# A change to a kernel

A Trainium2 kernel in raw Bass. Each change is traced through the code before it is run; then its result is given, and at the end why.

## The inputs

From the reference program:

~~~python
kernel_name = 'mk_gnn_resnorm_d4_gnn_r16_e3bad9'
~~~

The reference program's inputs, by name, type and shape:

~~~text
x: float32 [3125, 256]
src: int32 [100000]
dst: int32 [100000]
edge_type_8: int32 [100000]
edge_weight: float32 [100000]
edge_weight_n2: float32 [100000]
L0_gnn_gamma: float32 [256]
L0_gnn_beta: float32 [256]
L0_gnn_W_in: float32 [256, 256]
L0_gnn_b_in: float32 [256]
L0_gnn_W_out: float32 [256, 256]
L0_gnn_b_out: float32 [256]
L0_gnn_W_x2i: float32 [512, 512]
L0_gnn_b_x2i: float32 [512]
L0_gnn_W_h2h: float32 [256, 512]
L1_gnn_basis: float32 [4, 256, 256]
L1_gnn_w_comp: float32 [8, 4]
L1_gnn_bias: float32 [256]
L2_gnn_W: float32 [256, 256]
L2_gnn_b_lin: float32 [256]
L2_gnn_att: float32 [4, 128]
L2_gnn_b_conv: float32 [256]
L3_gnn_weight: float32 [8, 256, 256]
L3_gnn_bias: float32 [256]
~~~

## The kernel

This version passes the check below. Parts that the changes do not touch are left out, as marked.

~~~python
from contextlib import ExitStack
import numpy as np
import concourse.bass as bass
from concourse import mybir
F32 = mybir.dt.float32
BF16 = mybir.dt.bfloat16
I32 = mybir.dt.int32
I16 = mybir.dt.int16
ALU = mybir.AluOpType
ACT = mybir.ActivationFunctionType
AX = mybir.AxisListType
P = 128
N = 3125
E = 100000
D = 256
R = 8
NB = 4
H = 4
DH = D // H
T = -(-N // P)
NP = T * P
# ... lines 22 to 24 left out
GRP = 4
RING = 4
BODY = GRP * RING
EC = -(-E // (P * BODY)) * BODY
EH = EC // 2
EARLY = 7 * BODY
GRAIN = (2, 1)
CHUNKS = tuple(-(-(-(-E // (P * grain)) + T) * grain // GRP) * GRP for grain in GRAIN)
CH = CHUNKS[0]
GROUPS = CH // GRP
# ... lines 35 to 39 left out
RW = 8
W_ROW = D + 4
SEG = DH + 3
# ... lines 43 to 46 left out
SRING = 6
# ... lines 48 to 52 left out
        self.eng, self.sem, self.n, self.base, self.k = eng, sem, 0, None, 0
# ... lines 54 to 77 left out
    def sb(self, name, shape, dt=F32):
        return self.ctx.enter_context(self.nc.sbuf_tensor(f"{self.tag}_{name}", shape, dt))
    def ps(self, name, shape, dt=F32):
        return self.ctx.enter_context(self.nc.psum_tensor(f"{self.tag}_{name}", shape, dt))
    def sem(self, name):
        self.sems.append(self.nc.alloc_semaphore(f"{self.tag}_{name}"))
        return self.sems[-1]
class Shared:
    pass
def make_constants(nc, g):
    with ExitStack() as ctx:
        m = Mem(nc, ctx, "const")
        made = m.sem("made")
        nums = m.sb("nums", [P, P], I32)
        own_num = m.sb("own_num", [P, 1], I32)
        chunk_nums = m.sb("chunk_nums", [P, CHP], I32)
        block = ctx.enter_context(nc.Block())
        @block.gpsimd
        def _(pool):
            nc.gpsimd.iota(nums[:], [[1, P]], base=0, channel_multiplier=0).then_inc(made, 1)
            nc.gpsimd.iota(own_num[:], [[0, 1]], base=0, channel_multiplier=1).then_inc(made, 1)
            nc.gpsimd.iota(chunk_nums[:], [[P, CHP]], base=0, channel_multiplier=0).then_inc(made, 1)
            nc.gpsimd.memset(g.ident[:], 0.0).then_inc(made, 1)
            nc.gpsimd.memset(g.earlier[:], 1.0).then_inc(made, 1)
            nc.gpsimd.memset(g.ones_b[:], 1.0)
            nc.gpsimd.memset(g.ones_f[:], 1.0)
            pool.wait_ge(made, 5)
            nc.gpsimd.tensor_copy(g.iota[:], nums[:])
            nc.gpsimd.tensor_copy(g.chunk_start[:], chunk_nums[:])
            nc.gpsimd.tensor_copy(g.own[:], own_num[:])
            nc.gpsimd.affine_select(out=g.ident[:], in_=g.ident[:], compare_op=ALU.not_equal, fill=1.0,
                                    base=0, pattern=[[-1, P]], channel_multiplier=1).then_inc(made, 1)
            pool.wait_ge(made, 6)
            nc.gpsimd.tensor_copy(g.ident_b[:], g.ident[:])
            nc.gpsimd.affine_select(out=g.earlier[:], in_=g.earlier[:], compare_op=ALU.is_gt, fill=0.0,
                                    base=0, pattern=[[1, P]], channel_multiplier=-1)
def sort_edges(nc, g, a, rec_dram, h_dram, rows_dram, gate_dram):
    src, dst, etype, w_in, w_out = (a[n] for n in ("src", "dst", "edge_type_8", "edge_weight", "edge_weight_n2"))
    rows_at = rows_dram.ap().rearrange("(p c) w -> p c w", c=ROWC)
    with ExitStack() as ctx:
# ... lines 118 to 122 left out
        rec = g.acc[:].rearrange("p t d -> p (t d)")[:, 0:EC * RW].rearrange("p (c w) -> p c w", w=RW)
# ... lines 124 to 170 left out
        landed = [m.sem(f"landed_{r}") for r in range(RING)]
        numbered, tail_cleared, holes_cleared, ended, widened, holes_placed = (m.sem(n) for n in (
# ... lines 173 to 176 left out
        x_in, masked, summed, squared, h_ready, h_out = (m.sem(n) for n in (
# ... lines 178 to 186 left out
        unit = later[0:1, 5 * D - 4:5 * D - 1]
# ... lines 188 to 193 left out
        block = ctx.enter_context(nc.Block())
# ... lines 195 to 489 left out
        def _(act):
            def stage(at, r):
                s = slice(r * GRP, (r + 1) * GRP)
                nc.scalar.copy(ring_place[:, s], place[:, bass.ds(at, GRP)])
                nc.scalar.copy(ring_rec[:, s, :], rec[:, bass.ds(at, GRP), :]).then_inc(staged, 1)
            def turn_of(i):
                for r in range(RING):
                    act.wait_ge(landed[r], i * (16 * GRP))
# ... lines 498 to 510 left out
        def _(pool):
            nc.gpsimd.iota(spare_i[:], [[0, 1]], base=P * (CHP + 2), channel_multiplier=2 * P).then_inc(numbered, 1)
            nc.gpsimd.iota(early[:, 7 * EC:7 * EC + TRASHES * -(-CHP // TRASHES)].bitcast(I32),
                           [[0, -(-CHP // TRASHES)], [1, TRASHES]], base=CHP,
                           channel_multiplier=ROWC).then_inc(numbered, 1)
# ... lines 516 to 533 left out
            with pool.Fori(0, steps) as i:
                for r in range(RING):
                    pool.wait_ge(staged, i * RING + (r + 1))
                    pool.sem_inc(tick, 1)
                    for j in range(r * GRP, (r + 1) * GRP):
                        pool.indirect_dma_start(rec_dram.ap(), bass.IndirectOffsetOnAxis(
                            ap=ring_place[:, j:j + 1], axis=0), ring_rec[:, j, :], None).then_inc(landed[r], 16)
def hole_columns(nc, hole_at, first, count):
    return nc.values_load_multi_w_load_instructions(
        hole_at[0:1, first:first + count], engines=[mybir.EngineType.SP], min_val=0, max_val=ROWC - GRAIN[1],
        skip_runtime_bounds_check_because="ends of buckets, or the spare columns behind them")[1]
def spread_rows(nc, g, rec_dram, rows_dram):
    FIRST_COLS = SRING * BODY
    with ExitStack() as ctx:
        m = Mem(nc, ctx, "spread")
        rows = m.sb("rows", [P, SRING * GRP, W_ROW])
# ... lines 550 to 553 left out
        p_t = m.ps("p_t", [P, 2, 2 * GRP, P], BF16)
# ... lines 555 to 557 left out
        landed = [m.sem(f"landed_{r}") for r in range(SRING)]
        first_in, rest_in = m.sem("first_in"), m.sem("rest_in")
        block = ctx.enter_context(nc.Block())
# ... lines 561 to 572 left out
        def _(sp):
            sp.dma_start(g.rec[0][:, 0:FIRST_COLS, :], rec_at[:, 0:FIRST_COLS, :]).then_inc(first_in, 16)
            sp.dma_start(g.rec[0][:, FIRST_COLS:CHP, :], rec_at[:, FIRST_COLS:CHP, :]).then_inc(rest_in, 16)
            for r in range(SRING):
                sp.wait_ge(landed[r], 16 * GRP * ((total - r + SRING - 1) // SRING))
        @block.scalar
        def _(act):
            def stage(i, r):
                if beyond(i, r):
                    return
                if not (isinstance(i, int) and i * STURN + r < SRING):
                    act.wait_ge(landed[r % SRING], i * (16 * GRP * (STURN // SRING)) + 16 * GRP * (r // SRING))
# ... lines 585 to 588 left out
                nc.scalar.copy(ring_end[:, slot(r), :], g.rec[0][:, bass.ds(at, GRP), :]).then_inc(staged, 1)
            def back_of(i, r):
# ... lines 591 to 594 left out
                nc.scalar.copy(hot_t[:, r % 4, :, :], p_t[:, r % 2, 0:GRP, :]).then_inc(back, 1)
# ... lines 596 to 665 left out
        def _(pool):
            def turn_of(i, count):
                for r in range(count):
                    pool.wait_ge(row_made, i * STURN + (r + 4))
                    for j in range(slot(r).start, slot(r).stop):
# ... lines 671 to 687 stand in the diff
        out_sums = m.ps("out_sums", [P, 4, 512])
# ... lines 689 to 708 stand in the diff
                nc.scalar.copy(ring_row[:, slot(n)], g.rec[0][:, n * GRP:(n + 1) * GRP, 0])
                nc.scalar.copy(ring_end[:, slot(n), :], g.rec[0][:, n * GRP:(n + 1) * GRP, 2:4]).then_inc(staged, 1)
            def keep(n):
                act.wait_ge(streamed[n % RING], n // RING * 16 + 16)
                nc.scalar.copy(g.rec[1][:, n * GRP:(n + 1) * GRP, :], out_rows[:, slot(n), D + 1:D + 3]).then_inc(kept, 1)
                for q in range(GRP):
                    last = nc.scalar.activation(far[:, n % 2, q, :], g.iota[:, 0:P], ACT.Abs, scale=-1.0,
                                                bias=out_rows[:, n % RING * GRP + q, D + 2:D + 3])
                last.then_inc(far_made, 1)
                act.wait_ge(far_made, n + 1)
                if n >= RING:
                    act.wait_ge(out_summed, n - RING + 1)
                nc.scalar.activation(out_hot[:, slot(n), :], far[:, n % 2, :, :], ACT.Relu, scale=-1.0,
# ... lines 722 to 727 stand in the diff
                act.wait_ge(summed, n - RING + 1)
                stage(n)
                if n < OUT_GROUPS:
# ... lines 731 to 744 stand in the diff
                    pe.wait_ge(out_hot_ready, n + 1)
                    for q in range(GRP):
                        j, unit, of = n % RING * GRP + q, n * PER[1] + q // GRAIN[1], q % GRAIN[1]
                        if of == 0 and unit >= 4:
                            pe.wait_ge(out_added, unit - 3)
                        last = nc.tensor.matmul(out_sums[:, unit % 4, 0:width], out_hot[:, j, :],
# ... lines 751 to 762 stand in the diff
        def _(dve):
            tiles = [[], []]
            def build(n):
                dve.wait_ge(staged, n + 1)
                for j in range(slot(n).start, slot(n).stop):
                    last = nc.vector.tensor_scalar(hot[:, j, :], g.iota[:, 0:P], ring_end[:, j, 0:1],
                                                   ring_end[:, j, 1:2], ALU.is_equal, ALU.mult)
                last.then_inc(hot_ready, 1)
            def target(k, acc, unit):
                if unit % 16 == 0:
                    tiles[k][:] = tiles_of(nc, mybir.EngineType.DVE, g, k, unit)
                return acc[:, bass.ds(tiles[k][unit % 16], 1), 0:width].rearrange("p t d -> p (t d)")
            def add_out(n):
                dve.wait_ge(out_summed, n + 1)
                for unit in range(n * PER[1], (n + 1) * PER[1]):
# ... lines 778 to 780 left out
                    nc.vector.tensor_tensor(at, out_sums[:, unit % 4, 0:width], at, ALU.add).then_inc(out_added, 1)
            def add_in(n):
                dve.wait_ge(summed, n + 1)
                for unit in range(n * PER[0], (n + 1) * PER[0]):
# ... lines 785 to 787 left out
                    nc.vector.tensor_tensor(at, sums[:, unit % 4, 0:width], at, ALU.add).then_inc(added, 1)
            build(0)
            build(1)
            for n in range(GROUPS):
                if n < OUT_GROUPS:
                    add_out(n)
                if n + 2 < GROUPS:
                    build(n + 2)
                add_in(n)
            dve.wait_ge(added, GROUPS * PER[0])
            dve.wait_ge(out_added, OUT_GROUPS * PER[1])
def aggregate(nc, g, tag, k, table, words, word, end, acc):
    width = words
# ... lines 801 to 806 stand in the diff
        hot = m.sb("hot", [P, body, P])
# ... lines 808 to 813 stand in the diff
        added = m.sem("added")
        landed = [m.sem(f"landed_{r}") for r in range(ring)]
# ... lines 816 to 821 stand in the diff
                if n >= ring:
# ... lines 823 to 845 stand in the diff
        def _(dve):
            def build(n):
                dve.wait_ge(staged, n + 1)
                for j in range(slot(n).start, slot(n).stop):
                    last = nc.vector.tensor_scalar(hot[:, j, :], g.iota[:, 0:P], ring_end[:, j:j + 1], None,
# ... lines 851 to 855 left out
            for n in range(groups):
                if n + ahead < groups:
                    build(n + ahead)
                dve.wait_ge(summed, n + 1)
                for unit in range(n * per, (n + 1) * per):
# ... lines 861 to 865 left out
                    nc.vector.tensor_tensor(at, sums[:, unit % slots, 0:width], at, ALU.add).then_inc(added, 1)
# ... lines 867 to 911 left out
def tiles_of(nc, engine, g, k, unit):
    return nc.values_load_multi_w_load_instructions(
        g.unit_tile[k][0:1, unit:min(unit + 16, CHUNKS[k] // GRAIN[k])], engines=[engine], min_val=0, max_val=T,
        skip_runtime_bounds_check_because="sort_edges counts them up from 0 and cuts them off at T")[1]
# ... lines 916 to 935 left out
def gated_update(nc, g, a, mixer, gate_dram):
    with ExitStack() as ctx:
# ... lines 938 to 941 left out
        turned = m.sb("turned", [P, 2, 4, P])
# ... lines 943 to 947 left out
        p_t = m.ps("p_t", [P, 2, 4, P])
# ... lines 949 to 953 left out
        block = ctx.enter_context(nc.Block())
        @block.sync
        def _(sp):
            sp.dma_start(w_all[:], gate_dram[0].ap().rearrange("(s p) i -> p s i", p=P)).then_inc(loaded, 16)
            sp.dma_start(b_all[:], gate_dram[1].ap()).then_inc(loaded, 16)
            for t in range(4):
                sp.dma_start(from_h[:, t % 4, :], gate_dram[2].ap()[t * P:(t + 1) * P, :]).then_inc(h_in[t % 4], 16)
            for n in range(P // R):
                sp.dma_start(mixer.comp[n * R:(n + 1) * R, :], a["L1_gnn_w_comp"]).then_inc(mixer.comp_in, 16)
            sp.dma_start(mixer.w[:, 0, :, :], a["L1_gnn_basis"].rearrange("b i o -> (b i) o")
                         .rearrange("(r p) o -> p r o", p=P)).then_inc(mixer.loaded, 16)
            for t in range(4, T):
                sp.wait_ge(acted, t - 3)
                sp.dma_start(from_h[:, t % 4, :], gate_dram[2].ap()[t * P:(t + 1) * P, :]).then_inc(h_in[t % 4], 16)
            sp.wait_ge(mixer.loaded, 16)
            sp.wait_ge(mixer.made, 6)
        @block.gpsimd
        def _(pool):
            pool.wait_ge(mixer.comp_in, 16 * (P // R))
            for s in range(2):
                nc.gpsimd.tensor_copy(mixer.mix[:, s, :].rearrange("p (j b) -> p j b", b=NB),
                                      mixer.comp[:].unsqueeze(1).broadcast_to([P, P // NB, NB])
                                      ).then_inc(mixer.made, 1)
            pool.wait_ge(mixer.made, 2)
            for s in range(2):
                v = mixer.mix[:, s, :].rearrange("p (j b) -> p j b", b=NB)
                nc.gpsimd.affine_select(out=v, in_=v, compare_op=ALU.is_ge, fill=0.0, base=P * s,
                                        pattern=[[-R, P // NB], [0, NB]], channel_multiplier=1).then_inc(mixer.made, 1)
            pool.wait_ge(mixer.made, 4)
            for s in range(2):
                v = mixer.mix[:, s, :].rearrange("p (j b) -> p j b", b=NB)
                nc.gpsimd.affine_select(out=v, in_=v, compare_op=ALU.is_ge, fill=0.0, base=R - 1 - P * s,
                                        pattern=[[R, P // NB], [0, NB]], channel_multiplier=-1).then_inc(mixer.made, 1)
        @block.tensor
        def _(pe):
            def transposes(t):
# ... lines 990 to 997 left out
                nc.tensor.transpose(p_s[0:3, t % 2, 0:P], sides[:, t, :], g.ident[:]).then_inc(side_turn, 1)
# ... lines 999 to 1012 left out
        def _(act):
            def back_of(t):
                act.wait_ge(turn, t + 1)
                if t >= 2:
                    act.wait_ge(gates, t - 1)
                nc.scalar.copy(turned[:, t % 2, :, :], p_t[:, t % 2, :, :]).then_inc(back, 1)
            back_of(0)
            for t in range(T):
                if t + 1 < T:
                    back_of(t + 1)
                act.wait_ge(joined, t + 1)
                if t >= 2:
                    act.wait_ge(done, t - 1)
                nc.scalar.activation(gate[:, t % 2, 0, :], from_h[:, t % 4, 0:D], ACT.Tanh, scale=0.5)
                nc.scalar.activation(gate[:, t % 2, 1, :], from_h[:, t % 4, D:2 * D], ACT.Tanh).then_inc(acted, 1)
            roots.root(act, ln.root[:], g.ln_rstd[:])
        @block.vector
        def _(dve):
# ... lines 1031 to 1046 left out
            def update(t):
                x, new, part = g.x[:, t, :], gate[:, t % 2, 1, :], gate[:, t % 2, 0, :]
# ... lines 1049 to 1073 left out
def relation_tables(nc, g, a, tag, t_dram, bias_ap, mixer=None):
    parts = 1 if mixer else 2
    with ExitStack() as ctx:
# ... lines 1077 to 1079 left out
        turned = m.sb("turned", [P, 2, 2, P])
        mixed = m.sb("mixed", [P, 2, P])
        table = m.sb("table", [P, 2, R, D])
        p_t = m.ps("p_t", [P, 2, 4, P])
# ... lines 1084 to 1087 left out
        stored = [m.sem(f"stored_{q}") for q in range(2)]
        block = ctx.enter_context(nc.Block())
        @block.sync
        def _(sp):
            sp.dma_start(bias[:], row_of_all(bias_ap)).then_inc(bias_in, 16)
            if not mixer:
                for s in range(2):
                    sp.dma_start(w[:, s, :, :], a["L3_gnn_weight"][:, s * P:(s + 1) * P, :]
                                 .rearrange("r p o -> p r o")).then_inc(loaded, 16)
            for t in range(T):
                sp.wait_ge(low_out, t + 2)
                sp.wait_ge(high_out, t + 2)
                sp.dma_start(t_dram.ap()[t * P * R:(t + 1) * P * R, :].rearrange("(p r) d -> p (r d)", r=R),
                             table[:, t % 2, :, :].rearrange("p r d -> p (r d)")).then_inc(stored[t % 2], 16)
            sp.wait_ge(stored[0], 16 * (T // 2 + 1))
            sp.wait_ge(stored[1], 16 * (T // 2))
# ... lines 1104 to 1145 left out
        def _(act):
            def back_of(t):
                act.wait_ge(turn, t + 1)
                if t >= 2:
                    if mixer:
                        act.wait_ge(mixing, t - 1)
                    else:
                        act.wait_ge(product, 2 * (t - 1))
                nc.scalar.copy(turned[:, t % 2, :, :], p_t[:, t % 2, 0:2, :]).then_inc(back, 1)
            act.sem_inc(low_out, 1)
            back_of(0)
            for t in range(T):
                if t + 1 < T:
                    back_of(t + 1)
                act.wait_ge(product, t * 2 + 1)
                if t >= 2:
                    act.wait_ge(stored[t % 2], 16 * (t // 2))
                nc.scalar.copy(table[:, t % 2, 0:4, :], p_o[:, 0:2, :, :].rearrange("p a b d -> p (a b) d")
                               ).then_inc(low_out, 1)
# ... lines 1165 to 1189 left out
def relu_update(nc, g, tag, out=None):
    groups = ((0, 8), (8, 15), (15, 20), (20, T - 1)) if out is not None else ()
    tail = LAST // 16 * 16
    with ExitStack() as ctx:
        m = Mem(nc, ctx, tag)
        vec, normed, stored = m.sem("vec"), m.sem("normed"), m.sem("stored")
        roots, ln = Roots(nc, m), NormTiles(m)
        block = ctx.enter_context(nc.Block())
        @block.scalar
        def _(act):
            roots.root(act, ln.root[:], g.ln_rstd[:])
        @block.sync
        def _(sp):
            for lo, hi in groups:
                sp.wait_ge(normed, hi)
                sp.dma_start(out[lo * P:hi * P, :].rearrange("(t p) d -> p t d", p=P), g.x[:, lo:hi, :]
                             ).then_inc(stored, 16)
            if groups:
                sp.wait_ge(normed, T)
                sp.dma_start(out[(T - 1) * P:(T - 1) * P + tail, :], g.x[0:tail, T - 1, :]).then_inc(stored, 16)
                sp.dma_start(out[(T - 1) * P + tail:N, :], g.x[tail:LAST, T - 1, :]).then_inc(stored, 16)
                sp.wait_ge(stored, 16 * (len(groups) + 2))
        @block.vector
        def _(dve):
            c = Count(dve, vec)
            v = Vector(nc, dve, c, roots)
            def add(t):
                c.step(nc.vector.scalar_tensor_tensor(g.x[:, t, :], g.acc[:, t, 0:D], 0.0, g.x[:, t, :],
                                                      ALU.max, ALU.add))
            add(0)
            for t in range(T):
                if t + 1 < T:
                    add(t + 1)
                c.wait(1 if t + 1 < T else 0)
                c.step(nc.vector.bn_stats(ln.stats[:, t, :], g.x[:, t, :]))
            c.wait()
            norm_scales(g, ln, v)
            for t in range(T):
                normal_tile(nc, g, t).then_inc(normed, 1)
            dve.wait_ge(normed, T)
# ... lines 1230 to 1257 left out
def hyperbolic_prepare(nc, g, a, msg_dram):
    EXT = 1 + 2 * H * H
    OUT = D + EXT
    GROUPS = ((0, 4), (4, 8), (8, 12), (12, 16), (16, 20), (20, T))
    with ExitStack() as ctx:
# ... lines 1263 to 1269 left out
        turned = m.sb("turned", [P, 2, 2, P])
# ... lines 1271 to 1275 left out
        p_t = m.ps("p_t", [P, 2, 4, P])
# ... lines 1277 to 1288 left out
        block = ctx.enter_context(nc.Block())
# ... lines 1290 to 1300 left out
        def _(sp):
# ... lines 1302 to 1313 left out
            def send(run):
                if run[0] == "whole":
                    _, lo, hi, h = run
                    for q in range(H):
                        first = lo * P * H + q - h * N
# ... lines 1319 to 1323 left out
                first = (t * P + p_lo) * H + q_lo - h * N
# ... lines 1325 to 1337 left out
        def _(pool):
            nc.gpsimd.memset(cols[:], 0.0).then_inc(cleared, 1)
            nc.gpsimd.memset(mask[:], 1.0).then_inc(masked, 1)
            pool.wait_ge(masked, 1)
            v = mask[:].rearrange("p t (q h) -> p t q h", h=H)
            nc.gpsimd.affine_select(out=v, in_=v, compare_op=ALU.is_ge, fill=0.0, base=0,
                                    pattern=[[P * H, T], [1, H], [-N, H]], channel_multiplier=H).then_inc(masked, 1)
            pool.wait_ge(masked, 2)
            nc.gpsimd.affine_select(out=v, in_=v, compare_op=ALU.is_ge, fill=0.0, base=N - 1,
                                    pattern=[[-P * H, T], [-1, H], [N, H]], channel_multiplier=-H).then_inc(masked, 1)
# ... lines 1348 to 1382 left out
        def _(act):
# ... lines 1384 to 1394 left out
            def back_of(t):
# ... lines 1396 to 1398 left out
                nc.scalar.copy(turned[:, t % 2, :, :], p_t[:, t % 2, 0:2, :]).then_inc(back, 1)
# ... lines 1400 to 1446 left out
        def _(dve):
# ... lines 1448 to 1573 left out
            v.tt(Y[:, :, :, DH], sel[:, :, H:2 * H], over_features(S["c"], H), ALU.mult)
            v.tt(left[:], Y[:, :, :, DH], Y_half[:, :, :, 2 * DH + 1], ALU.subtract)
            c.step(nc.vector.tensor_copy(Y_half[:, :, :, 2 * DH + 4], left_half[:, :, :, 1]))
            c.step(nc.vector.tensor_tensor(Y_half[:, :, :, 2 * DH + 5], left[:], left_half[:, :, :, 1], ALU.subtract))
            c.step(nc.vector.tensor_tensor(Y[:, :, :, DH + 1], sel[:, :, 0:H], over_features(S["c"], H), ALU.mult))
            c.wait()
            dve.sem_inc(scored, 1)
            for t in range(T):
                if by_dve(t):
# ... lines 1583 to 1596 stand in the diff
        short = m.ps("short", [P, GRP, H, P])
        minus_local = m.sb("minus_local", [P, CHP])
        best = m.sb("best", [P, T, H])
        tmp = m.sb("tmp", [P, T, H])
        rest = m.sb("rest", [P, (T + 1) * 2 * H])
        p_t = m.ps("p_t", [P, 2, H, P])
        p_l = m.ps("p_l", [P, STRIPS, P])
        local_of = m.sb("local_of", [P, STRIPS, P], BF16)
        local_turn, local_made, local_out = (m.sem(n) for n in ("local_turn", "local_made", "local_out"))
# ... lines 1606 to 1618 stand in the diff
                sp.dma_start(g.scores[:, 0:T - 1, h, :], msg_dram.ap()[0:(T - 1) * P, at].rearrange(
                    "(t p) w -> p t w", p=P)).then_inc(scores_in, 16)
                sp.dma_start(g.scores[0:tail, T - 1, h, :], msg_dram.ap()[(T - 1) * P:(T - 1) * P + tail, at]
                             ).then_inc(scores_in, 16)
                sp.dma_start(g.scores[tail:LAST, T - 1, h, :], msg_dram.ap()[(T - 1) * P + tail:N, at]
                             ).then_inc(scores_in, 16)
            sp.wait_ge(local_made, 3)
            sp.dma_start(local_dram.ap()[0:(STRIPS - 1) * P, :].rearrange("(k c) e -> c k e", c=P),
# ... lines 1627 to 1638 stand in the diff
            def stage(at, r):
                nc.scalar.copy(ring_row[:, r * GRP:(r + 1) * GRP],
                               g.rec[0][:, bass.ds(at, GRP), 0]).then_inc(staged, 1)
            act.wait_ge(placed, 1)
            def distance(at, r):
                for q in range(GRP):
                    last = nc.scalar.activation(away[:, r * GRP + q, :], g.iota[:, 0:P], ACT.Abs, scale=STEP,
# ... lines 1646 to 1663 stand in the diff
            nc.scalar.copy(local_of[0:LEFT, STRIPS - 1, :], p_l[0:LEFT, STRIPS - 1, :]).then_inc(local_made, 1)
            for n in range(RING, GROUPS):
                i, r = divmod(n, RING)
                refill(i, r)
                if r == RING - 1 and i <= T + 1:
                    nc.scalar.activation(g.acc[:, i - 1, :], g.iota[:, 0:1].broadcast_to([P, D + H]), ACT.Copy, scale=0.0)
            for n in range(GROUPS - RING, GROUPS):
                keep_scores(n // RING, n % RING)
# ... lines 1672 to 1683 stand in the diff
            last.then_inc(local_turn, 1)
            pe.wait_ge(placed, 1)
# ... lines 1686 to 1703 stand in the diff
                    last = nc.tensor.transpose(p_t[:, t % 2, h, :], high[:, t, h, :], g.ident[:])
                last.then_inc(turn, 1)
        @block.vector
        def _(dve):
# ... lines 1708 to 1711 left out
            nc.vector.tensor_scalar(minus_local[:], g.rec[0][:, :, 2], -STEP, None, ALU.mult).then_inc(placed, 1)
            v.did(nc.vector.memset(g.big[:, 0:(T + 1) * H * P], -STEP))
            for c in range(CH):
                unit = c // GRAIN[0]
                if unit % 16 == 0 and c % GRAIN[0] == 0:
                    tiles = tiles_of(nc, mybir.EngineType.DVE, g, 0, unit)
                dve.wait_ge(scored, c + 1)
# ... lines 1719 to 1724 left out
            for t in range(T):
                dve.wait_ge(turn, t + 1)
                nc.vector.tensor_reduce(best[:, t, :], p_t[:, t % 2, :, :], AX.X, ALU.max).then_inc(reduced, 1)
# ... lines 1728 to 1743 left out
def attend(nc, g, kept_dram, local_dram, msg_dram):
# ... lines 1745 to 1747 left out
    PER = GRP // GRAIN[0]
    SLOTS = 4 if GRAIN[0] == 2 else 6
    WIDE = RING * GRP
    SETS = -(-GROUPS // RING)
    FETCHED = 6
    with ExitStack() as ctx:
        m = Mem(nc, ctx, "att")
        rows = g.big[:, T * D:T * D + FETCHED * GRP * H * SEG].rearrange("p (c w) -> p c w", w=H * SEG)
# ... lines 1756 to 1759 left out
        hot = m.sb("hot", [P, RING, GRP - 1, P])
# ... lines 1761 to 1763 left out
        sums = m.ps("sums", [P, SLOTS, 512])
        p_s = m.ps("p_s", [P, 2, 512])
        (shared, hot_ready, first_ready, turned_ready, looked, alphas, exps, ready, summed, added, vec) = (
            m.sem(n) for n in ("shared", "hot_ready", "first_ready", "turned_ready", "looked", "alphas", "exps", "ready",
                               "summed", "added", "vec"))
        landed = [m.sem(f"landed_{r}") for r in range(FETCHED)]
        local_in = [m.sem(f"local_in_{u}") for u in range(2)]
        own_in, emptied = m.sem("own_in"), m.sem("emptied")
        block = ctx.enter_context(nc.Block())
        def held(u):
            return min(WIDE, CH - u * WIDE)
        kept_at = kept_dram.ap().rearrange("(p c) w -> p c w", c=CH)
        local_at = local_dram.ap().rearrange("c e -> (c e)")
        @block.sync
        def _(sp):
            def stream(n):
                s = n % FETCHED * GRP
                sp.dma_start(rows[:, s:s + GRP, :], kept_at[:, n * GRP:(n + 1) * GRP, :]
                             ).then_inc(landed[n % FETCHED], 16)
# ... lines 1783 to 1807 left out
            for h in range(H):
                at, of = slice(h * SEG, h * SEG + DH), slice(h * DH, (h + 1) * DH)
# ... lines 1810 to 1813 left out
                sp.dma_start(g.y[tail:LAST, T - 1, of], msg_dram.ap()[(T - 1) * P + tail:N, at]).then_inc(own_in, 16)
# ... lines 1815 to 1817 left out
        def _(pool):
            for n in range(GROUPS):
                pool.wait_ge(summed, n + 1)
                for q in range(1, GRP):
                    last = nc.gpsimd.tensor_scalar(hot[:, n % RING, q - 1, :], g.iota[:],
                                                   g.rec[0][:, n * GRP + q, 2:3], None, ALU.is_equal)
                last.then_inc(hot_ready, 1)
        @block.scalar
        def _(act):
            def expose(n):
                at = n % RING * GRP
                of = n % RING * GRP
                act.wait_ge(alphas, n // RING + 1)
                act.wait_ge(summed, n + 1)
# ... lines 1832 to 1834 left out
            for n in range(GROUPS):
# ... lines 1836 to 1838 left out
                act.wait_ge(landed[n % FETCHED], 16 * (n // FETCHED + 1))
# ... lines 1840 to 1847 left out
        def _(pe):
# ... lines 1849 to 1866 left out
            pe.sem_inc(summed, RING)
# ... lines 1868 to 1870 left out
            for n in range(GROUPS):
# ... lines 1872 to 1875 left out
                for q in range(GRP):
                    c, unit, of = n % RING * GRP + q, n * PER + q // GRAIN[0], q % GRAIN[0]
# ... lines 1878 to 1882 left out
                last.then_inc(summed, 1)
# ... lines 1884 to 1959 left out
def finish_and_tables(nc, g, a, o_dram, t_dram, bias_ap):
# ... lines 1961 to 1963 left out
    with ExitStack() as ctx:
# ... lines 1965 to 1973 left out
        turned = m.sb("turned", [P, 2, 2, P])
        table = m.sb("table", [P, 2, R, D])
        p_t = m.ps("p_t", [P, 2, 4, P])
# ... lines 1977 to 1984 left out
        stored = [m.sem(f"stored_{q}") for q in range(2)]
        block = ctx.enter_context(nc.Block())
# ... lines 1987 to 1990 left out
        def _(sp):
# ... lines 1992 to 1999 left out
            def fetch(h):
                lo, hi = upto[h - 1] if h else 0, upto[h]
                sp.wait_ge(head_out[h], 48)
                sp.dma_start(o[:, lo:hi, :], o_dram.ap()[lo * P:hi * P, :].rearrange("(t p) d -> p t d", p=P)
                             ).then_inc(out_in[h], 16)
# ... lines 2005 to 2027 left out
        def _(pool):
            pool.wait_ge(divided, H)
            pool.wait_ge(bias_in, 16)
            nc.gpsimd.memset(g.acc[:, T, :], 0.0)
            for t in range(T):
                last = nc.gpsimd.tensor_copy(g.acc[:, t, 0:D], bias[:])
            last.then_inc(refilled, 1)
# ... lines 2035 to 2213 left out
def build(nc, a, out):
    dram = lambda name, shape: nc.dram_tensor(name, shape, F32)
    h_dram = dram("batch_normed", (NP, D))
# ... lines 2217 to 2220 left out
    msg_dram, kept_dram = dram("messages", (N, H * SEG)), dram("kept_rows", (P * CH, H * SEG))
# ... lines 2222 to 2227 left out
        g.ident = m.sb("ident", [P, P])
# ... lines 2229 to 2233 left out
        g.rec = [m.sb("rec_0", [P, CHP, RW]), m.sb("rec_1", [P, CHP, 2])]
# ... lines 2235 to 2243 left out
        g.big = m.sb("big", [P, (T + 1) * H * P])
# ... lines 2245 to 2279 left out
~~~

## The check

Each version is built for the chip and then run in the instruction-level simulator with its race detector on. The run must end, and the outputs must be finite and agree with the reference within bounds. A version can fail by a data race, a semaphore race, a deadlock, NaN or inf, wrong values, a read of memory that it has not written, or a refusal by the build. The simulator fills memory that was never written with NaN and refuses most reads of bytes that still belong to an earlier tile.

## Change 1, to the kernel above

~~~diff
--- before.py
+++ after.py
@@ -671,17 +671,26 @@
                         pool.indirect_dma_start(rows_dram.ap(), bass.IndirectOffsetOnAxis(
                             ap=ring_place[:, j:j + 1], axis=0), rows[:, j, :], None).then_inc(landed[r % SRING], 16)
             in_full(turn_of)
+def fetch_row(nc, engine, queue, known, nums, p, out, table):
+    if p % 16 == 0:
+        known[:] = nc.values_load_multi_w_load_instructions(
+            nums[:, p:p + 16], engines=[engine], min_val=0, max_val=table.shape[0] - 1,
+            skip_runtime_bounds_check_because="sort_edges cuts the rows of all edges and holes off at the last one")[1]
+    return queue.dma_start(out[p:p + 1, :], table[bass.ds(known[p % 16], 1), :])
 def both_sums(nc, g, h_dram, rows_dram):
     width = D + 1
+    by_hand = (68, 132, 196)
     OUT_GROUPS = CHUNKS[1] // GRP
     PER = [GRP // grain for grain in GRAIN]
     with ExitStack() as ctx:
         m = Mem(nc, ctx, "both")
         rows = m.sb("rows", [P, BODY, width])
         out_rows = m.sb("out_rows", [P, BODY, W_ROW])
+        hand_rows = m.sb("hand_rows", [P, 5, width])
+        nums = m.sb("nums", [GRP, len(by_hand), P], I32)
         hot = m.sb("hot", [P, BODY, P])
         out_hot = m.sb("out_hot", [P, BODY, P])
-        far = m.sb("far", [P, 2, GRP, P])
+        far = m.sb("far", [P, 2, GRP, P], BF16)
         ring_row = m.sb("ring_row", [P, BODY], I32)
         ring_end = m.sb("ring_end", [P, BODY, 2])
         sums = m.ps("sums", [P, 4, 512])
@@ -689,20 +698,39 @@
         ready, staged, hot_ready, far_made, out_hot_ready, summed, out_summed, added, out_added, kept = (
             m.sem(n) for n in ("ready", "staged", "hot_ready", "far_made", "out_hot_ready", "summed", "out_summed",
                                "added", "out_added", "kept"))
+        hand_in = {n: [m.sem(f"hand_in_{n}_{q}") for q in range(GRP)] for n in by_hand}
+        turned, numbered = m.sem("turned"), m.sem("numbered")
         landed = [m.sem(f"landed_{r}") for r in range(RING)]
         streamed = [m.sem(f"streamed_{r}") for r in range(RING)]
         block = ctx.enter_context(nc.Block())
         rows_at = rows_dram.ap().rearrange("(p c) w -> p c w", c=ROWC)
         def slot(n):
             return slice(n % RING * GRP, (n % RING + 1) * GRP)
+        def hand_at(n, q):
+            return hand_rows[:, (by_hand.index(n) * GRP + q) % 5, :]
+        def landings(n):
+            return 16 * GRP * sum(k % RING == n % RING and k not in by_hand for k in range(n + 1))
         @block.sync
         def _(sp):
+            known = []
+            def fetch(first, last):
+                for k in range(first, min(last, len(by_hand) * GRP * P)):
+                    c, r = divmod(k, P)
+                    n, q = by_hand[c // GRP], c % GRP
+                    if c >= 5 and r == 0:
+                        sp.wait_ge(summed, by_hand[(c - 5) // GRP] + 1)
+                    fetch_row(nc, mybir.EngineType.SP, sp, known, nums[q:q + 1, c // GRP, :], r, hand_at(n, q)[:, 0:D],
+                              h_dram.ap()).then_inc(hand_in[n][q], 16)
             for n in range(OUT_GROUPS):
                 if n >= RING:
                     sp.wait_ge(out_summed, n - RING + 1)
                     sp.wait_ge(kept, n - RING + 1)
                 sp.dma_start(out_rows[:, slot(n), :],
                              rows_at[:, n * GRP:(n + 1) * GRP, :]).then_inc(streamed[n % RING], 16)
+                if n == RING - 1:
+                    sp.wait_ge(numbered, 1)
+                if n >= RING - 1:
+                    fetch((n - RING + 1) * 8, (n - RING + 2) * 8)
         @block.scalar
         def _(act):
             def stage(n):
@@ -722,6 +750,8 @@
                                      bias=1.0).then_inc(out_hot_ready, 1)
             for n in range(RING):
                 stage(n)
+            act.wait_ge(turned, 1)
+            nc.scalar.copy(nums[:], sums[0:GRP, 0:len(by_hand), 0:P]).then_inc(numbered, 1)
             for n in range(RING):
                 keep(n)
             for n in range(RING, GROUPS):
@@ -731,14 +761,21 @@
                     keep(n)
         @block.gpsimd
         def _(pool):
+            nc.gpsimd.memset(hand_rows[:, :, D:width], 1.0)
             nc.gpsimd.memset(rows[:, :, D:width], 1.0).then_inc(ready, 1)
             for n in range(GROUPS):
+                if n in by_hand:
+                    continue
                 pool.wait_ge(staged, n + 1)
                 for j in range(slot(n).start, slot(n).stop):
                     pool.indirect_dma_start(rows[:, j, 0:D], None, h_dram.ap(), bass.IndirectOffsetOnAxis(
                         ap=ring_row[:, j:j + 1], axis=0)).then_inc(landed[n % RING], 16)
         @block.tensor
         def _(pe):
+            for i, n in enumerate(by_hand):
+                last = nc.tensor.transpose(sums[0:GRP, i, 0:P], g.rec[0][:, n * GRP:(n + 1) * GRP, 0], g.ident[:])
+            last.then_inc(turned, 1)
+            pe.wait_ge(numbered, 1)
             pe.wait_ge(ready, 1)
             for n in range(GROUPS):
                 if n < OUT_GROUPS:
@@ -751,12 +788,16 @@
                                                 out_rows[:, j, 0:width], start=of == 0, stop=of == GRAIN[1] - 1)
                     last.then_inc(out_summed, 1)
                 pe.wait_ge(hot_ready, n + 1)
-                pe.wait_ge(landed[n % RING], n // RING * (16 * GRP) + 16 * GRP)
+                if n not in by_hand:
+                    pe.wait_ge(landed[n % RING], landings(n))
                 for q in range(GRP):
                     j, unit, of = n % RING * GRP + q, n * PER[0] + q // GRAIN[0], q % GRAIN[0]
                     if of == 0 and unit >= 4:
                         pe.wait_ge(added, unit - 3)
-                    last = nc.tensor.matmul(sums[:, unit % 4, 0:width], hot[:, j, :], rows[:, j, :],
+                    if n in by_hand:
+                        pe.wait_ge(hand_in[n][q], 16 * P)
+                    last = nc.tensor.matmul(sums[:, unit % 4, 0:width], hot[:, j, :],
+                                            hand_at(n, q) if n in by_hand else rows[:, j, :],
                                             start=of == 0, stop=of == GRAIN[0] - 1)
                 last.then_inc(summed, 1)
         @block.vector
@@ -801,6 +842,8 @@
     ring = 2 * RING
     body, groups, per = ring * GRP, CHUNKS[k] // GRP, GRP // GRAIN[k]
     ahead, slots = ring - 2, 16
+    by_sp = (60, 120, 180)
+    by_hand = by_sp
     with ExitStack() as ctx:
         m = Mem(nc, ctx, tag)
         rows = m.sb("rows", [P, body, width])
@@ -808,6 +851,10 @@
         ring_row = m.sb("ring_row", [P, body], I32)
         ring_end = m.sb("ring_end", [P, body])
         sums = m.ps("sums", [P, slots, 8 * 512 // slots])
+        hand_rows = g.big[:, 0:1 * 2 * GRP * width].rearrange("p (o b c w) -> p o b c w", o=1, b=2, w=width)
+        nums = m.sb("nums", [GRP, len(by_hand), P], I32)
+        hand_in = {n: [m.sem(f"hand_in_{n}_{q}") for q in range(GRP)] for n in by_hand}
+        turned, numbered = m.sem("turned"), m.sem("numbered")
         staged = m.sem("staged")
         hot_ready = m.sem("hot_ready")
         summed = m.sem("summed")
@@ -816,6 +863,22 @@
         block = ctx.enter_context(nc.Block())
         def slot(n):
             return slice(n % ring * GRP, (n % ring + 1) * GRP)
+        def hand_at(n):
+            i = by_hand.index(n)
+            return hand_rows[:, i // len(by_sp), i % len(by_sp) % 2, :, :]
+        def landings(n):
+            return 16 * GRP * sum(k % ring == n % ring and k not in by_hand for k in range(n + 1))
+        @block.sync
+        def _(sp):
+            known = []
+            sp.wait_ge(numbered, 1)
+            for i, n in enumerate(by_sp):
+                if i >= 2:
+                    sp.wait_ge(summed, by_sp[i - 2] + 1)
+                for q in range(GRP):
+                    for p in range(P):
+                        fetch_row(nc, mybir.EngineType.SP, sp, known, nums[q:q + 1, i, :], p, hand_at(n)[:, q, :],
+                                  table).then_inc(hand_in[n][q], 16)
         @block.scalar
         def _(act):
             for n in range(groups):
@@ -823,23 +886,36 @@
                     act.wait_ge(summed, n - ring + 1)
                 nc.scalar.copy(ring_row[:, slot(n)], g.rec[k][:, n * GRP:(n + 1) * GRP, word])
                 nc.scalar.copy(ring_end[:, slot(n)], g.rec[k][:, n * GRP:(n + 1) * GRP, end]).then_inc(staged, 1)
+                if n == 1:
+                    act.wait_ge(turned, 1)
+                    nc.scalar.copy(nums[:], sums[0:GRP, 0:len(by_hand), 0:P]).then_inc(numbered, 1)
         @block.gpsimd
         def _(pool):
             for n in range(groups):
+                if n in by_hand:
+                    continue
                 pool.wait_ge(staged, n + 1)
                 for j in range(slot(n).start, slot(n).stop):
                     pool.indirect_dma_start(rows[:, j, 0:words], None, table, bass.IndirectOffsetOnAxis(
                         ap=ring_row[:, j:j + 1], axis=0)).then_inc(landed[n % ring], 16)
         @block.tensor
         def _(pe):
+            for i, n in enumerate(by_hand):
+                last = nc.tensor.transpose(sums[0:GRP, i, 0:P], g.rec[k][:, n * GRP:(n + 1) * GRP, word], g.ident[:])
+            last.then_inc(turned, 1)
+            pe.wait_ge(numbered, 1)
             for n in range(groups):
-                pe.wait_ge(landed[n % ring], n // ring * (16 * GRP) + 16 * GRP)
+                if n not in by_hand:
+                    pe.wait_ge(landed[n % ring], landings(n))
                 pe.wait_ge(hot_ready, n + 1)
                 for q in range(GRP):
                     j, unit, of = n % ring * GRP + q, n * per + q // GRAIN[k], q % GRAIN[k]
                     if of == 0 and unit % 2 == 0 and unit >= slots:
                         pe.wait_ge(added, unit - slots + 2)
-                    last = nc.tensor.matmul(sums[:, unit % slots, 0:width], hot[:, j, :], rows[:, j, :],
+                    if n in by_hand:
+                        pe.wait_ge(hand_in[n][q], 16 * P)
+                    last = nc.tensor.matmul(sums[:, unit % slots, 0:width], hot[:, j, :],
+                                            hand_at(n)[:, q, :] if n in by_hand else rows[:, j, :],
                                             start=of == 0, stop=of == GRAIN[k] - 1)
                 last.then_inc(summed, 1)
         @block.vector
@@ -1583,14 +1659,21 @@
                     nc.vector.tensor_scalar(seg(t), seg(t), S["c"][:, t:t + 1], None, ALU.mult).then_inc(finished_v, 1)
 def neighbour_max(nc, g, msg_dram, kept_dram, local_dram):
     tail = LAST // 16 * 16
+    RING = 6
+    BODY = RING * GRP
+    by_hand = (70, 134, 198)
     STRIPS = -(-CH // P)
     LEFT = CH - (STRIPS - 1) * P
     with ExitStack() as ctx:
         m = Mem(nc, ctx, "nmax")
         rows = m.sb("rows", [P, BODY, H * SEG])
+        hand_rows = m.sb("hand_rows", [P, 2, GRP, H * SEG])
+        nums = m.sb("nums", [GRP, len(by_hand), P], I32)
         halves = rows[:].bitcast(BF16).rearrange("p c (h w) -> p c h w", w=2 * SEG)
         PARTS_AT = (2 * DH + 1, 2 * DH + 4, 2 * DH + 5)
+        hand_halves = hand_rows[:].bitcast(BF16).rearrange("p b c (h w) -> p b c h w", w=2 * SEG)
         sj_of = rows[:].rearrange("p c (h w) -> p c h w", w=SEG)[:, :, :, DH]
+        hand_sj = hand_rows[:].rearrange("p b c (h w) -> p b c h w", w=SEG)[:, :, :, :, DH]
         ring_row = m.sb("ring_row", [P, BODY], I32)
         away = m.sb("away", [P, BODY, P], BF16)
         minus_ident = m.sb("minus_ident", [P, P], BF16)
@@ -1606,13 +1689,29 @@
         staged, scored, taken, vec, turn, reduced, placed, away_ready = (m.sem(n) for n in (
             "staged", "scored", "taken", "vec", "turn", "reduced", "placed", "away_ready"))
         emptied, scores_in = m.sem("emptied"), m.sem("scores_in")
+        hand_in = {n: [m.sem(f"hand_in_{n}_{q}") for q in range(GRP)] for n in by_hand}
+        hand_turned, numbered, hand_out, kept = (m.sem(n) for n in ("hand_turned", "numbered", "hand_out", "kept"))
         landed = [m.sem(f"landed_{r}") for r in range(RING)]
         stored = [m.sem(f"stored_{r}") for r in range(RING)]
         kept_at = kept_dram.ap().rearrange("(p c) w -> p c w", c=CH)
         block = ctx.enter_context(nc.Block())
         high = g.big[:, 0:(T + 1) * H * P].rearrange("p (t h n) -> p t h n", h=H, n=P)
+        def landings(n):
+            return 16 * GRP * sum(k % RING == n % RING and k not in by_hand for k in range(n + 1))
+        def storings(n):
+            return 16 * sum(k % RING == n % RING and k not in by_hand for k in range(n))
         @block.sync
         def _(sp):
+            known = []
+            def fetch(first, last):
+                for k in range(first, min(last, len(by_hand) * GRP * P)):
+                    i, q, p = k // (GRP * P), k // P % GRP, k % P
+                    if i >= 2 and q == p == 0:
+                        sp.wait_ge(scored, (by_hand[i - 2] + 1) * GRP)
+                        sp.wait_ge(kept, i - 1)
+                        sp.wait_ge(hand_out, 16 * (i - 1))
+                    fetch_row(nc, mybir.EngineType.SP, sp, known, nums[q:q + 1, i, :], p, hand_rows[:, i % 2, q, :],
+                              msg_dram.ap()).then_inc(hand_in[by_hand[i]][q], 16)
             sp.wait_ge(emptied, 1)
             for h in range(H):
                 at = slice(h * SEG + DH, h * SEG + DH + 2)
@@ -1627,12 +1726,22 @@
                          local_of[:, 0:STRIPS - 1, :]).then_inc(local_out, 16)
             sp.dma_start(local_dram.ap()[(STRIPS - 1) * P:CH, :], local_of[0:LEFT, STRIPS - 1, :]).then_inc(local_out, 16)
             for n in range(GROUPS):
-                i, r = divmod(n, RING)
-                sp.wait_ge(landed[r], i * (16 * GRP) + 16 * GRP)
-                sp.dma_start(kept_at[:, n * GRP:(n + 1) * GRP, :],
-                             rows[:, r * GRP:(r + 1) * GRP, :]).then_inc(stored[r], 16)
+                r = n % RING
+                if n == 0:
+                    sp.wait_ge(numbered, 1)
+                if n in by_hand:
+                    for q in range(GRP):
+                        sp.wait_ge(hand_in[n][q], 16 * P)
+                    sp.dma_start(kept_at[:, n * GRP:(n + 1) * GRP, :],
+                                 hand_rows[:, by_hand.index(n) % 2, :, :]).then_inc(hand_out, 16)
+                else:
+                    sp.wait_ge(landed[r], landings(n))
+                    sp.dma_start(kept_at[:, n * GRP:(n + 1) * GRP, :],
+                                 rows[:, r * GRP:(r + 1) * GRP, :]).then_inc(stored[r], 16)
+                fetch(n * 8, n * 8 + 8)
             for r in range(RING):
-                sp.wait_ge(stored[r], 16 * ((GROUPS - r + RING - 1) // RING))
+                sp.wait_ge(stored[r], 16 * sum(k % RING == r and k not in by_hand for k in range(GROUPS)))
+            sp.wait_ge(hand_out, 16 * len(by_hand))
             sp.wait_ge(local_out, 32)
         @block.scalar
         def _(act):
@@ -1646,18 +1755,26 @@
                                                 bias=minus_local[:, bass.ds(at + q, 1)])
                 last.then_inc(away_ready, 1)
             def keep_scores(i, r):
-                act.wait_ge(landed[r], i * (16 * GRP) + 16 * GRP)
                 at = i * BODY + r * GRP
+                if at // GRP in by_hand:
+                    for q in range(GRP):
+                        act.wait_ge(hand_in[at // GRP][q], 16 * P)
+                    nc.scalar.copy(g.rec[0][:, at:at + GRP, 4:4 + H],
+                                   hand_sj[:, by_hand.index(at // GRP) % 2, :, :]).then_inc(kept, 1)
+                    return
+                act.wait_ge(landed[r], landings(at // GRP))
                 nc.scalar.copy(g.rec[0][:, at:at + GRP, 4:4 + H], sj_of[:, r * GRP:(r + 1) * GRP, :])
             def refill(i, r):
                 keep_scores(i - 1, r)
                 act.wait_ge(scored, (i * RING + r + 1 - RING) * GRP)
-                act.wait_ge(stored[r], i * 16)
+                act.wait_ge(stored[r], storings(i * RING + r))
                 stage(i * BODY + r * GRP, r)
                 distance(i * BODY + r * GRP, r)
             for r in range(RING):
                 stage(r * GRP, r)
                 distance(r * GRP, r)
+            act.wait_ge(hand_turned, 1)
+            nc.scalar.copy(nums[:], p_t[0:GRP, 0, 0:len(by_hand), :]).then_inc(numbered, 1)
             act.wait_ge(local_turn, 1)
             nc.scalar.copy(local_of[:, 0:GRP, :], p_l[:, 0:GRP, :]).then_inc(local_made, 1)
             nc.scalar.copy(local_of[:, GRP:STRIPS - 1, :], p_l[:, GRP:STRIPS - 1, :]).then_inc(local_made, 1)
@@ -1672,12 +1789,17 @@
         @block.gpsimd
         def _(pool):
             for n in range(GROUPS):
+                if n in by_hand:
+                    continue
                 pool.wait_ge(staged, n + 1)
                 for j in range(n % RING * GRP, (n % RING + 1) * GRP):
                     pool.indirect_dma_start(rows[:, j, :], None, msg_dram.ap(), bass.IndirectOffsetOnAxis(
                         ap=ring_row[:, j:j + 1], axis=0)).then_inc(landed[n % RING], 16)
         @block.tensor
         def _(pe):
+            for i, n in enumerate(by_hand):
+                last = nc.tensor.transpose(p_t[0:GRP, 0, i, :], g.rec[0][:, n * GRP:(n + 1) * GRP, 0], g.ident[:])
+            last.then_inc(hand_turned, 1)
             for k in range(STRIPS):
                 count = min(P, CH - k * P)
                 last = nc.tensor.transpose(p_l[0:count, k, :], g.rec[0][:, k * P:k * P + count, 2], g.ident[:])
@@ -1686,18 +1808,23 @@
             for n in range(GROUPS):
                 r = n % RING
                 pe.wait_ge(away_ready, n + 1)
-                pe.wait_ge(landed[r], n // RING * (16 * GRP) + 16 * GRP)
+                if n not in by_hand:
+                    pe.wait_ge(landed[r], landings(n))
                 for q in range(GRP):
                     j = r * GRP + q
+                    if n in by_hand:
+                        pe.wait_ge(hand_in[n][q], 16 * P)
+                    halves_of = hand_halves[:, by_hand.index(n) % 2, q, :, :] if n in by_hand else halves[:, j, :, :]
                     if n:
                         pe.wait_ge(taken, (n - 1) * GRP + q + 1)
                     nc.tensor.matmul(short[:, q, :, :], minus_ident[:],
                                      away[:, j, :].unsqueeze(1).broadcast_to([P, H, P]), start=True, stop=False)
                     for part in PARTS_AT:
                         last = nc.tensor.matmul(short[:, q, :, :], g.ident_b[:],
-                                                halves[:, j, :, part].unsqueeze(2).broadcast_to([P, H, P]),
+                                                halves_of[:, :, part].unsqueeze(2).broadcast_to([P, H, P]),
                                                 start=False, stop=part == PARTS_AT[-1])
                     last.then_inc(scored, 1)
+            pe.wait_ge(numbered, 1)
             for t in range(T):
                 pe.wait_ge(reduced, t + 1)
                 for h in range(H):
~~~

### Trace

1. Hunks, in order.
 - New `fetch_row`: 16 row numbers into SP registers, one row per DMA.
 - `both_sums`: `by_hand` (68, 132, 196), `hand_rows` [P,5,257], `nums` I32 [4,3,128], `far` to BF16, `hand_in`, `turned`, `numbered`; SP fetches, transposes into `sums`, ACT copy, skips on Pool, new landing counts.
 - `aggregate`: groups 60, 120, 180, `hand_rows` in `g.big`, a new sync block, same scheme.
 - `neighbour_max`: RING 6, BODY 24, groups 70, 134, 198, `hand_rows` [P,2,4,268], transposes into `p_t`, `kept`, `hand_out`, new store counts.

2. Sizes. T=25. CHUNKS[0]=(391+25)*2=832, so GROUPS=208. CHUNKS[1]=782+25=807, rounded to 808, so OUT_GROUPS=202. All hand groups lie below 202.

3. Row numbers in `both_sums`. `transpose(sums[0:GRP, i, 0:P], g.rec[0][:, n*GRP:(n+1)*GRP, 0], g.ident[:])` gives [4,128], fp32 in and out, into banks 0 to 2. ACT waits `turned` 1, which sits on the last transpose; the Trainium skill's TensorE page says matmuls complete in program order, so all three are done. ACT writes all of `nums`, and then PE's `pe.wait_ge(numbered, 1)` stands before its first matmul into `sums`. SP waits `numbered` at n=3, before any fetch. `nums[q, i, p]` equals word 0 of partition p, chunk n*4+q, which is what `ring_row` held. ACT needs only staging before `turned`, so there is no cycle.

4. Five-slot reuse in `both_sums`. Chunk c uses slot c%5. Chunks 0 to 4 need no wait. c=5 takes slot 0 from chunk 0 (group 68) and waits `summed` 69. c=8 takes slot 3 from chunk 3: (8-5)//4=0, again 69. c=9 takes chunk 4's slot (group 132): waits 133. c=11 replaces chunk 6, also 133. Each wait covers the old reader.

5. Could SP wait for a group whose data it has yet to send? Fetches go 8 per n from n=3. Chunk 3 ends at k=511, at n=66; chunk 5 starts at k=640, at n=83, with streams 0 to 83 already issued, so group 68 can finish. Chunk 7 ends at n=130; chunk 9 starts at k=1152, at n=147, after stream 132. Chunk 11 ends at k=1535, at n=194. The loop reaches n=201, so all 1536 rows are sent. `known` survives the cuts of eight, since p%16==0 alone reloads it.

6. Ones column. `hand_rows[:, :, D:width]` is set by Pool just before the memset that increments `ready`. Each Q7 core takes the second after its share of the first, and completion needs all cores, so `ready` covers both. DMAs write columns 0:256 only. PE waits `ready`, then `hand_in[n][q]` for 2048=16*128, the complete total on a semaphore of its own; a partial total cannot meet it.

7. `landings`. Slot 0 in `both_sums`: group 64 is the 17th landing, 17*64=1088; group 68 is skipped; group 72 waits 18*64. Pool skips the same groups. Group 72's landing starts after `staged` 73, itself after `summed` 69, so a later group cannot fill an earlier count. Hand groups are still staged, so `staged` and `hot_ready` stay contiguous.

8. `far` in BF16. It holds |iota - end|, which becomes Relu(1-far). Integers through 256 are exact in bf16, and larger ones round to something far above 1, so a one-hot stays exact. `end` is an integer: the other path compares the same kind of word with `is_equal`. ACT's `far_made` wait is unchanged.

9. `aggregate`. Slots are 256 wide, so transposes 0 and 1 share bank 0 and 2 is in bank 1. None accumulate, and PE waits `numbered` before reusing them. ACT makes the copy at n==1, with no dependence on `summed`. Group 180 takes group 60's buffer after `summed` 61. Ring 8: 60 and 180 use slot 4, 120 uses slot 0; `landings` and the Pool skip agree. PE awaits every `hand_in`, so all DMAs are consumed.

10. Does `g.big` hold anything live there? The view takes 8*width words from its start. `relu_update` reads `g.x` and `g.acc`; the other users printed here, `high` and the attention rows, are in separate blocks. The callers and the value of `acc` are left out, so this stays a residual risk.

11. `neighbour_max` with RING 6. ACT refills n=6..207, keeping groups 0..201; the tail keeps 202..207. `g.acc[:, i-1, :]` is cleared at r==5 for i=1..26; the last such i is 33, so all 26 are cleared. `at = i*24 + r*4 = 4n`, so `at // GRP` is n.

12. Stores. Before n=76, `storings(76)` counts groups 4,10,...,64, eleven in all, omitting 70: 176. SP put exactly those on `stored[4]`, so rows slot 4 is free. `away` slot reuse waits `scored` for group 70. The closing wait omits hand groups and adds `hand_out` 48.

13. Hand buffers here. Index 2 starts at k=1024, n=128, waiting `scored` 284, `kept` 1, `hand_out` 16: PE, ACT and the store of group 70. SP issued that store at n=70, and ACT kept it at refill 76, before group 128 was staged. The second `hand_out` comes at n=134, so 16 has one source. Fetches end at n=63, 127 and 191, ahead of 70, 134 and 198.

14. PSUM in `neighbour_max`: `short` 4 banks, `p_t` 2, `p_l` 2, eight in all as before. The transposes use `p_t` bank 0; PE reuses it only after `numbered`. ACT's `hand_turned` wait precedes `local_turn`, matching PE's order.

15. Views. 268 words as BF16 are 536, or [4,134]; `halves_of[:, :, part]` is [P,4], as before. `hand_sj[:, b, :, :]` is [P,4,4], matching words 4:8. Operands are legal: PE reads SBUF, ACT reads PSUM.

16. Space. `both_sums` grows by 5140+1536-2048=4628 bytes from about 53.7 KB. `neighbour_max` reaches roughly 49 KB and `aggregate` about 51 KB, both below the old `both_sums`. The resident total includes omitted tensors and cannot be formed.

17. Weighing. The riskiest new access is the five-slot refill, closed by `sp.wait_ge(summed, by_hand[(c - 5) // GRP] + 1)`. No ordering fault was found; space in `both_sums` and the `g.big` alias remain only as unseen risks. The forecast is that the version will pass.

Verdict before the run: it passes the check (chance of passing: 83 in 100).

### Result

The version passed the check. It also gave the right result on a Trainium2 chip.

## Why change 1 passed

A near version deadlocked:

~~~text
DeadlockException: Deadlock detected!
simulate(): machine quiescent with 5 timeline(s) still parked — deadlock:
  The program has branches, so an instruction said to be still to come may never run.
  Core 0: SP is stuck at I-84863 (EventSemaphore, just after kernel.py:1739): nmax_stored_4 (Sem139) is 528 and must be >= 544. Everything found on this core that adds to it has run; SP I-84846 (DMACopy, kernel.py:1739) is the last in program order.
[cut]
~~~

From that version to this one:

~~~diff
--- before.py
+++ after.py
@@ -1741,5 +1741,5 @@
                 fetch(n * 8, n * 8 + 8)
             for r in range(RING):
-                sp.wait_ge(stored[r], storings(GROUPS + r))
+                sp.wait_ge(stored[r], 16 * sum(k % RING == r and k not in by_hand for k in range(GROUPS)))
             sp.wait_ge(hand_out, 16 * len(by_hand))
             sp.wait_ge(local_out, 32)
~~~

The place that could most easily have broken is the drain of the stores in `neighbour_max`. With 208 groups and `RING = 6`, slot 4 stores groups 4, 10, ..., 202. That is 34 groups, less hand group 70, whose store increments `hand_out` instead. So `stored[4]` ends at 33*16 = 528. The new line `16 * sum(k % RING == r and k not in by_hand for k in range(GROUPS))` asks for exactly 528.

The near version asked `storings(GROUPS + r)`. That helper selects a slot by `n % RING`, and 208 % 6 = 4, so `GROUPS + r` names slot (r + 4) % 6. For r = 4 it counts slot 2: groups 2, 8, ..., 206 are 35, less 134, so 34, or 544. The message shows this pair: `nmax_stored_4` "is 528 and must be >= 544", with every increment already run.

By the same count r = 5 would ask 560 of a final 544, which the run did not reach. r = 0 and r = 1 asked 16 too little, so those waits did not cover the last store; what that alone would cause is not run.

The rule comes from the code: a final wait must not ask for more than the increments its own semaphore receives, and a closing wait that is to cover the last store by itself must equal them.

The trace in hindsight. The forecast was right. Step 12 decided the place of the near fault, but only with "The closing wait omits hand groups"; it counted 176 for an earlier refill and no final totals. Those are 544, 560, 544, 560, 528, 544 for slots 0 to 5, and the new sum matches each. Step 10 left the `g.big` alias open and step 16 the space total, both resting on left-out lines; the build and the run settle them for this kernel. Step 8 took `end` as an integer from a comparison elsewhere, which the correct values support.

To carry over. When groups are taken out of a ring of stores, count each slot's final increments against its closing wait. Check too that a helper choosing the slot by `n % RING` is called with an n of that slot when the group count is not a multiple of the ring.
